# A change to a kernel

A Trainium2 kernel in raw Bass. Each change is traced through the code before it is run; then its result is given, and at the end why.

## The inputs

From the reference program:

~~~python
kernel_name = 'mk_decoder_preln_d1_seqx_r8_5ca915'
~~~

The reference program's inputs, by name, type and shape:

~~~text
x: float32 [8, 256, 128]
ctx_1024: float32 [8, 256, 128]
L0_attn_latent_queries: float32 [1, 64, 16, 8]
L0_attn_W_k: float32 [128, 128]
L0_attn_W_v: float32 [128, 128]
L0_attn_W_g: float32 [1024, 128]
L0_attn_W_p: float32 [128, 128]
L0_xattn_igate_kernel: float32 [384, 4]
L0_xattn_igate_bias: float32 [4]
L0_xattn_fgate_kernel: float32 [384, 4]
L0_xattn_fgate_bias: float32 [4]
L0_xattn_rms_scale: float32 [32]
L0_ffn_gate_w: float32 [8, 128]
L0_ffn_we_gate: float32 [8, 128, 128]
L0_ffn_we_up: float32 [8, 128, 128]
L0_ffn_we_down: float32 [8, 128, 128]
L0_ffn_ws_gate: float32 [256, 128]
L0_ffn_ws_up: float32 [256, 128]
L0_ffn_ws_down: float32 [128, 256]
~~~

## The kernel

This version passes the check below. Parts that the changes do not touch are left out, as marked.

~~~python
from contextlib import ExitStack
import numpy as np
import concourse.bass as bass
from concourse import mybir
ALU = mybir.AluOpType
ACT = mybir.ActivationFunctionType
AX_X = mybir.AxisListType.X
F32 = mybir.dt.float32
BF16 = mybir.dt.bfloat16
U32 = mybir.dt.uint32
F32R = mybir.dt.float32r
B, T, C = 8, 256, 128
P = 128
TT = T // P
NT = B * TT
H, L, D = 16, 64, 8
HP = H // 2
NH, HD = 4, 32
BH = B * NH
E, I = 8, 128
NSH = 2
CAP = 640
BLK = 4
NB = NT // BLK
WV = 2 * D + 1
VCOLS = HP * TT * WV
LN_EPS = 1e-5
RMS_EPS = 1e-6
ATTN_DVE_STEPS = 15
MIX_DVE_STEPS = 8
NEG = -1.0e30
WARM = 16
def constants():
# ... lines 34 to 39 left out
    return {
# ... lines 41 to 43 left out
        "latent_mask": np.tile(latent, (1, 8)).astype(np.float32),
        "causal_mask": np.where(i[:, None] <= i[None, :], 0.0, NEG).astype(np.float32),
        "before": (i[:, None] < i[None, :]).astype(np.float32),
        "expert_ids": np.tile(np.repeat(np.arange(E), NT)[None, :], (P, 1)).astype(np.float32),
    }
class Chain:
    def __init__(self, eng, sem):
        self.eng, self.sem, self.total, self.base, self.k = eng, sem, 0, 0, 0
    def loop(self, t, per):
        self.total += self.k
        self.base, self.per, self.k = self.total + t * per, per, 0
    def end(self, n):
        assert self.k == self.per, f"steps in the loop: {self.k}"
        self.total += n * self.per
        self.base, self.k = self.total, 0
    def count(self, ins):
        self.k += 1
        ins.then_inc(self.sem, 1)
    def wait(self):
        self.eng.wait_ge(self.sem, self.base + self.k)
    def step(self, ins):
        self.count(ins)
        self.wait()
def decoder_layer(nc, a, out):
    scale = 1.0 / float(np.sqrt(D))
    qk_scale = 1.0 / float(np.sqrt(HD))
    with ExitStack() as ctx:
        def sb(name, shape, dt=F32):
            return ctx.enter_context(nc.sbuf_tensor(name, shape, dt))
        def pb(name, shape):
            return ctx.enter_context(nc.psum_tensor(name, shape, F32))
        def sem(name):
            return ctx.enter_context(nc.semaphore(name))
# ... lines 77 to 96 left out
        before, before_b = sb("before_s", [P, P]), sb("before_b", [P, P], BF16)
# ... lines 98 to 106 left out
        ve1, ve2, ve3 = (sb(f"ve{i}", [P, TT]) for i in (1, 2, 3))
        rs1, rs2, rs3 = (sb(f"rs{i}", [P, TT]) for i in (1, 2, 3))
        nb1, nb2, nb3 = (sb(f"nb{i}", [P, TT]) for i in (1, 2, 3))
        xn1, xn2, xn3 = (sb(f"xn{i}", [P, TT, C]) for i in (1, 2, 3))
        xnT, xkT = sb("xnT", [C, T]), sb("xkT", [C, P])
        xn_hi, xn_lo = sb("xn_hi", [C, T], F32R), sb("xn_lo", [C, T], F32R)
# ... lines 113 to 151 left out
        ps3, ps4 = pb("ps3", [P, 512]), pb("ps4", [P, 512])
# ... lines 153 to 164 left out
        var1_v, var2_v, var3_v = sem("var1_v"), sem("var2_v"), sem("var3_v")
        rs1_p, rs2_p, rs3_p = sem("rs1_p"), sem("rs2_p"), sem("rs3_p")
        xn1_a, xn2_a, xn3_a = sem("xn1_a"), sem("xn2_a"), sem("xn3_a")
        kT_v, v_a, gsub_v, ssub_v, at_v, lat_v, wn_v, x1_v = (sem(n) for n in ("kT_v", "v_a", "gsub_v", "ssub_v", "at_v", "lat_v", "wn_v", "x1_v"))
        kkv_v, gt_mm, gT_a, gates_mm, gr_a, flog_a, m_v, em_a, emT_mm, emT_a, cs_v, gi_p, giT_mm, giT_a, neg_v, dif_p = (
            sem(n) for n in ("kkv_v", "gt_mm", "gT_a", "gates_mm", "gr_a", "flog_a", "m_v", "em_a", "emT_mm", "emT_a", "cs_v", "gi_p", "giT_mm", "giT_a", "neg_v", "dif_p"))
        d_mm, qk_mm, d_a, c_v, pv_mm, hs_a, ht_mm = (sem(n) for n in ("d_mm", "qk_mm", "d_a", "c_v", "pv_mm", "hs_a", "ht_mm"))
        var4_v, y_v, y2_p, x2_p, x3_mm, x3_a = (
            sem(n) for n in ("var4_v", "y_v", "y2_p", "x2_p", "x3_mm", "x3_a"))
# ... lines 174 to 192 left out
        GROUPS = (range(0, B - 2), range(B - 2, B))
# ... lines 194 to 217 left out
        def _(pool):
# ... lines 219 to 235 left out
            def scale_bias(var_ready, b, mv, ve, rs, nb, applied, done):
                pool.wait_ge(var_ready, b + 1)
                if isinstance(b, int) and b > 0:
                    pool.wait_ge(applied, b)
                own.count(pool.tensor_tensor(nb, mv[:, :, 0], minus[:], ALU.mult))
                own.step(pool.tensor_tensor(ve, mv[:, :, 1], ln_eps[:], ALU.add))
                own.step(pool.tensor_tensor(rs, ve, mhalf[:, 0:TT], ALU.pow))
                pool.tensor_tensor(nb, nb, rs, ALU.mult).then_inc(done, 1)
            mh4 = mhalf[:].rearrange("p (n h) -> p n h", n=TT)
            def low_part(b):
                pool.wait_ge(xnT_a, b + 1)
                pool.tensor_tensor(xn_lo[:], xnT[:], xn_hi[:].bitcast(F32), ALU.subtract).then_inc(xnlo_p, 1)
            def attn_step(t, front=True, nxt=True, tail=True):
                if front:
                    low_part(t + 1)
                if nxt:
                    scale_bias(var1_v, t + 2, mv1, ve1[:], rs1[:], nb1[:], xn1_a, rs1_p)
                if tail:
                    scale_bias(var2_v, t - 1, mv2, ve2[:], rs2[:], nb2[:], xn2_a, rs2_p)
            scale_bias(var1_v, 0, mv1, ve1[:], rs1[:], nb1[:], xn1_a, rs1_p)
            low_part(0)
# ... lines 257 to 269 left out
            def key_rows(i):
                pool.wait_ge(cs_v, i + 1)
                if i:
                    pool.wait_ge(giT_mm, i)
                pool.tensor_tensor(gi[:], gr[i][0:BH, :], cs[:], ALU.subtract).then_inc(gi_p, 1)
                pool.wait_ge(gi_p, i + 1)
                own.step(pool.tensor_tensor(dif[:], gi[:, P:T], gi[:, 0:P], ALU.subtract))
                own.step(pool.tensor_copy(dif_b[:], dif[:]))
                own.count(pool.tensor_copy(dif3[i][0:BH, :], dif_b[:]))
                own.step(pool.tensor_tensor(dif_r[:], dif[:], dif_b[:], ALU.subtract))
            def key_low(i):
                own.step(pool.tensor_copy(dif_b[:], dif_r[:]))
                own.step(pool.tensor_copy(dif3[i][BH:2 * BH, :], dif_b[:]))
                pool.tensor_tensor(dif3[i][2 * BH:3 * BH, :], dif_r[:], dif_b[:], ALU.subtract).then_inc(dif_p, 1)
                pool.wait_ge(dif_p, i + 1)
# ... lines 285 to 288 left out
            def mix_step(t):
                b = t - 2
                if 0 <= b < B:
                    pool.wait_ge(var4_v, b + 1)
                    own.step(pool.tensor_tensor(ve4[:], v4[:], rms_eps[:], ALU.add))
                    own.step(pool.tensor_tensor(rs4[:], ve4[:], mh4, ALU.pow))
                    pool.wait_ge(y_v, b + 1)
                    pool.tensor_tensor(y2.rearrange("p n (h d) -> p (n h) d", h=NH), y1[:].rearrange("p n (h d) -> p (n h) d", h=NH),
                                       rs4[:].rearrange("p n h -> p (n h)").unsqueeze(2).to_broadcast([P, TT * NH, HD]),
                                       ALU.mult).then_inc(y2_p, 1)
                    pool.wait_ge(y2_p, b + 1)
                    pool.tensor_tensor(x[:, tiles(b), :], x[:, tiles(b), :], y2, ALU.add).then_inc(x2_p, 1)
                if 0 <= t - 3 < B:
                    scale_bias(var3_v, t - 3, mv3[(t - 3) % 2], ve3[:], rs3[:], nb3[:], xn3_a, rs3_p)
            for t in range(B + 3):
                mix_step(t)
# ... lines 305 to 308 left out
            def sum_experts(k, first, experts=E):
                for e in range(1, experts):
                    pool.wait_ge(yw_v, k * E + e + 1)
                    if e > 1:
                        pool.wait_ge(acc_p, k * (E - 1) + e - 1)
                    elif not first:
                        pool.wait_ge(fin_v, k)
                    pool.tensor_tensor(acc[:], acc[:] if e > 1 else yw[0][:], yw[e % 2][:], ALU.add).then_inc(acc_p, 1)
# ... lines 317 to 321 left out
        def _(act):
# ... lines 323 to 327 left out
            def copy_gates(b):
                act.wait_ge(gt_mm, b + 1)
                if isinstance(b, int) and b >= GROUPS[1][0]:
                    act.wait_ge(gates_mm, 1)
                act.copy(gT[:].rearrange("p n (g b h) -> p (n g) b h", g=2, b=B)[:, :, bass.ds(b, 1), :],
                         gates_ps.rearrange("p (a o h) -> p a o h", o=1, h=NH)).then_inc(gT_a, 1)
            def gate_rows(i):
                act.wait_ge(gates_mm, i + 1)
                act.wait_ge(rows_ld, 16 * len(rows_loads))
                act.activation(gr[i][:], group_rows, ACT.Identity, bias=gate_bias[:]).then_inc(gr_a, 1)
            def log_parts(i):
                f = slice(BH, 2 * BH)
                act.wait_ge(gr_a, i + 1)
                own.step(act.activation(f_abs[f, :], gr[i][f, :], ACT.Abs))
                own.step(act.activation(f_exp[f, :], f_abs[f, :], ACT.Exp, scale=-1.0))
                act.activation(f_log[f, :], f_exp[f, :], ACT.Ln, bias=1.0).then_inc(flog_a, 1)
            def exp_m(i):
                act.wait_ge(m_v, i + 1)
                if i:
                    act.wait_ge(emT_mm, i)
                act.activation(em[:], m_row[:], ACT.Exp, scale=-1.0).then_inc(em_a, 1)
            def exp_gates(b, n, first):
                act.wait_ge(gsub_v, 2 * b + n + 1)
                if not first:
                    act.wait_ge(et_mm, 2 * b + n - 1)
                act.activation(g_exp[:, n, :], g_sub[:, n, :], ACT.Exp, scale=scale).then_inc(ge_a, 1)
            def copy_xnT(b):
                act.wait_ge(xn_mm, b + 1)
                act.copy(xkT[:].rearrange("c (n t) -> c n t", n=TT), ps3[:, 0:T].rearrange("c (n t) -> c n t", n=TT)[:, :, 0:L])
                act.copy(xn_hi[:], ps3[:, 0:T])
                act.copy(xnT[:], ps3[:, 0:T]).then_inc(xnT_a, 1)
            def normalise(t, rs, nb, xn, ready, done):
                act.wait_ge(ready, t + 1)
                for n in range(TT):
                    ins = act.activation(xn[:, n, :], x[:, t * TT + n, :], ACT.Identity, bias=nb[:, n:n + 1], scale=rs[:, n:n + 1])
                ins.then_inc(done, 1)
            normalise(0, rs1, nb1, xn1, rs1_p, xn1_a)
            copy_xnT(0)
            act.wait_ge(zero_p, 1)
            def copy_qT(b):
                act.wait_ge(q_mm, b + 1)
                act.copy(qT[:, toks(b)], ps3[:, T:2 * T]).then_inc(qT_a, 1)
            def step(t, front=True, nxt=True, tail=True, q=True):
                if front:
                    act.wait_ge(kT_v, t + 1)
                    if tail:
                        act.wait_ge(at_mm, t)
                    vps = ps3[:, 2 * P:3 * P].rearrange("q (p j) -> q p j", p=HP)
                    va = vaug[:, 0:HP * TT * WV].rearrange("q (p n j) -> q p n j", p=HP, n=TT)
                    act.copy(va[0:64, :, 0, 0:2 * D], vps[0:64])
                    act.copy(va[64:128, :, 1, 0:2 * D], vps[64:128]).then_inc(v_a, 1)
                if q:
                    normalise(t - 2, rs2, nb2, xn2, rs2_p, xn2_a)
                if nxt:
                    normalise(t + 1, rs1, nb1, xn1, rs1_p, xn1_a)
                if front and not tail:
                    exp_gates(t, 0, True)
                if front:
                    act.wait_ge(ssub_v, t + 1)
                    if tail:
                        act.wait_ge(pt_mm, t)
                    act.activation(prob[:], s_sub[:], ACT.Exp, scale=scale).then_inc(p_a, 1)
                if tail:
                    act.wait_ge(wt_mm, t)
                    act.copy(wu[:].rearrange("p g t -> p (g t)"), ps4[:]).then_inc(wu_a, 1)
                if q:
                    copy_qT(t - 2)
                if front and tail:
                    exp_gates(t, 0, False)
                if q:
                    copy_gates(t - 2)
                def copy_pT():
                    act.wait_ge(pt_mm, t + 1)
                    if tail:
                        act.wait_ge(at_mm, t)
                    act.copy(pT[:], ps1[:]).then_inc(pT_a, 1)
                def copy_eT(n, ps):
                    act.wait_ge(et_mm, 2 * t + n + 1)
                    act.copy(eT[:, :, n * P:(n + 1) * P], ps[:].rearrange("p (h t) -> p h t", h=HP)).then_inc(eT_a, 1)
                gates_first = not tail
                if nxt:
                    act.wait_ge(g_mm, 2 * t + 2)
                    copy_xnT(t + 1)
                elif front:
                    copy_pT()
                    gate_rows(0)
                    log_parts(0)
                    exp_gates(t, 1, False)
                if front:
                    if tail:
                        act.wait_ge(wt_mm, t)
                    if gates_first:
                        copy_eT(0, ps0)
                    if nxt:
                        copy_pT()
                    if not gates_first:
                        copy_eT(0, ps0)
                if tail:
                    act.wait_ge(wn_mm, t)
                    act.copy(wnT[:], ps4[:, 0:T]).then_inc(wnT_a, 1)
                if front:
                    if nxt:
                        exp_gates(t, 1, not tail)
                    copy_eT(1, ps2)
            step(0, tail=False, q=False)
            step(1, q=False)
            with act.Fori(2, B - 1) as t:
                step(t)
            step(B - 1, nxt=False)
            def copy_xT(b):
                act.wait_ge(x3_mm, b + 1)
                act.copy(xT[:, toks(b)], ps3[:, 0:T])
                act.copy(x_hi[:, toks(b)], ps3[:, 0:T]).then_inc(x3_a, 1)
            def copy_q_last(b):
                act.wait_ge(q_mm, b + 1)
                act.copy(qT[:, toks(b)], ps3[:, T:2 * T]).then_inc(qT_a, 1)
            def decays(b, h):
                act.wait_ge(d_mm, NH * b + h + 1)
                if b:
                    act.wait_ge(c_v, NH * (b - 1) + h + 1)
                act.wait_ge(giT_a, group_of(b) + 1)
                act.activation(decay[:, h, :], halves(ps0, h)[:, 0:T + P], ACT.Exp, bias=giT[:, NH * b + h:NH * b + h + 1]).then_inc(d_a, 1)
            group_cols = lambda i: slice(NH * GROUPS[i][0], NH * GROUPS[i][-1] + NH)
            def copy_gi(i):
                act.wait_ge(giT_mm, i + 1)
                act.copy(giT[:, group_cols(i)], ps3[:, 2 * T - BH:2 * T][:, group_cols(i)]).then_inc(giT_a, 1)
            def copy_em(i):
                act.wait_ge(emT_mm, i + 1)
                act.copy(emT[:, :, group_cols(i)],
                         ps3[:, T:T + TT * BH].rearrange("p (n r) -> p n r", n=TT)[:, :, group_cols(i)]).then_inc(emT_a, 1)
            def evacuate(b):
                act.wait_ge(pv_mm, b + 1)
                if b:
                    act.wait_ge(ht_mm, b)
                act.activation(hs[:], ps3[:, 0:T], ACT.Identity, scale=rms_c[:])
                act.activation(sqT, ps3[:, 0:T], ACT.Square)
                act.copy(ss, ps3[:, T:2 * T]).then_inc(hs_a, 1)
            def mix_step(t, after=None):
                if 1 <= t <= 2:
                    copy_gates(B - 3 + t)
                if t < B:
                    decays(t, 2)
                    decays(t, 3)
                if t == 2:
                    gate_rows(1)
                if t >= 4:
                    normalise(t - 4, rs3, nb3, xn3, rs3_p, xn3_a)
                if 1 <= t <= B:
                    evacuate(t - 1)
                if t == 2:
                    log_parts(1)
                if t + 1 < B:
                    decays(t + 1, 0)
                    decays(t + 1, 1)
                if after:
                    after()
                if t == 1:
                    copy_q_last(B - 1)
                if t == 4:
                    exp_m(1)
                if t >= 4:
                    copy_xT(t - 4)
                if t == 4:
                    copy_gi(1)
                    copy_em(1)
            exp_m(0)
            copy_gi(0)
            decays(0, 0)
            decays(0, 1)
            act.wait_ge(wt_mm, B)
            act.copy(wu[:].rearrange("p g t -> p (g t)"), ps4[:]).then_inc(wu_a, 1)
            decays(0, 2)
            decays(0, 3)
            normalise(B - 2, rs2, nb2, xn2, rs2_p, xn2_a)
            act.wait_ge(wn_mm, B)
            act.copy(wnT[:], ps4[:, 0:T]).then_inc(wnT_a, 1)
            copy_em(0)
            decays(1, 0)
            decays(1, 1)
            copy_q_last(B - 2)
            normalise(B - 1, rs2, nb2, xn2, rs2_p, xn2_a)
            def silu(n, par):
                act.wait_ge(gu_mm, n + 1)
                if not (isinstance(n, int) and n < 2):
                    act.wait_ge(hh_v, n - 1)
                act.activation(si[par][:], halves(ps0, par), ACT.Silu).then_inc(si_a, 1)
            for t in range(1, B - 1):
                mix_step(t)
            mix_step(B - 1, after=lambda: silu(0, 0))
            mix_step(B, after=lambda: silu(1, 1))
            normalise(B - 3, rs3, nb3, xn3, rs3_p, xn3_a)
            silu(2, 0)
            copy_xT(B - 3)
            silu(3, 1)
            silu(4, 0)
            normalise(B - 2, rs3, nb3, xn3, rs3_p, xn3_a)
            copy_xT(B - 2)
            normalise(B - 1, rs3, nb3, xn3, rs3_p, xn3_a)
            silu(5, 1)
            copy_xT(B - 1)
            act.wait_ge(lsub_v, 1)
            act.activation(lexp, lsub, ACT.Exp).then_inc(lexp_a, 1)
            for n in range(6, NSH * NB):
                silu(n, n % 2)
            with act.Fori(0, NB) as k:
                for e in range(E):
                    silu(routed(k, e), e % 2)
        @block.vector
        def _(dve):
            own = Chain(dve, dve_own)
            tt = dve.tensor_tensor
            def stats(b, bn):
                for n in range(TT):
                    own.count(dve.bn_stats(bn[:, n, :], x[:, b * TT + n, :]))
            def moments(bn, mv, done):
                for n in range(TT):
                    ins = dve.bn_aggr(mv[:, n, :], bn[:, n, :])
                    if n < TT - 1:
                        own.count(ins)
                ins.then_inc(done, 1)
            dve.wait_ge(x0_ld, 16)
            stats(0, bn1)
            own.wait()
            moments(bn1, mv1, var1_v)
            for j in range(2):
                half = slice(512 * j, 512 * j + 512)
                if j == 0:
                    dve.wait_ge(wg_ld, 16)
                dve.tensor_copy(wg_hi[:, half], wg[:, half]).then_inc(wghi_v, 1)
            for j in range(2):
                half = slice(512 * j, 512 * j + 512)
                dve.wait_ge(wghi_v, j + 1)
                tt(wg_lo[:, half], wg[:, half], wg_hi[:, half].bitcast(F32), ALU.subtract).then_inc(wglo_v, 1)
            dve.wait_ge(ident_ld, 16)
            own.step(dve.tensor_copy(ident_b[:], ident[:]))
            eye = ident[:].rearrange("p (h l) -> p h l", h=2)
            own.step(tt(rep_b[:].rearrange("p (h l) -> p h l", h=2), eye[:, 0:1, :].to_broadcast([P, 2, L]),
                        eye[:, 1:2, :].to_broadcast([P, 2, L]), ALU.add))
            dve.wait_ge(mask_ld, 16 * len(mask_loads))
            own.step(dve.tensor_copy(latent_mask_b[:], latent_mask[:]))
            own.step(dve.tensor_copy(causal_b[:], causal[:]))
            own.step(dve.tensor_copy(before_b[:], before[:]))
            dve.tensor_copy(pick_h[:], ident[:].rearrange("p (h d) -> p h d", h=NH)[:, :, 0]).then_inc(const_v, 1)
            dve.tensor_reduce(ones_h[:], ident[:].rearrange("p (h d) -> p h d", h=NH), AX_X, ALU.add).then_inc(const_v, 1)
            for part in range(3):
                dve.tensor_copy(pick[BH * part:BH * part + BH], ident[0:BH, 0:BH]).then_inc(const_v, 1)
            def subtract_max(ps, n_groups, mx, dst, ready, count, used, used_count, done):
                dve.wait_ge(ready, count)
                if used is not None:
                    dve.wait_ge(used, used_count)
                v = ps[:].rearrange("p (g l) -> p g l", g=n_groups)
                own.step(dve.tensor_reduce(mx, v, AX_X, ALU.max))
                tt(dst.rearrange("p (g l) -> p g l", g=n_groups), v, mx.unsqueeze(2).to_broadcast([P, n_groups, L]),
                   ALU.subtract).then_inc(done, 1)
            def keys(b, nxt=True):
                if nxt:
                    stats(b + 1, bn1)
                dve.wait_ge(kv_mm, b + 1)
                if not (isinstance(b, int) and b == 0):
                    dve.wait_ge(s_mm, b)
                own.step(tt(k1[:], ps3[:, 0:P], cos[:], ALU.mult))
                own.step(tt(k2[:], ps3[:, P:2 * P], sin[:], ALU.mult))
                tt(kT[:], k1[:], k2[:], ALU.add).then_inc(kT_v, 1)
                if nxt:
                    moments(bn1, mv1, var1_v)
            def weights(t):
                dve.wait_ge(wtr_mm, t)
                w = ps4[:].rearrange("p (g j) -> p g j", j=32)
                own.step(dve.reciprocal(w_rden[:].rearrange("p (g h) -> p g h", h=2), w[:, :, 2 * D:2 * D + 2]))
                tt(wn[:].rearrange("p n (g h d) -> p (n g) h d", h=2, d=D),
                   w[:, :, 0:2 * D].rearrange("p g (h d) -> p g h d", h=2),
                   w_rden[:].rearrange("p (g h) -> p g h", h=2).unsqueeze(3).to_broadcast([P, TT * HP, 2, D]),
                   ALU.mult).then_inc(wn_v, 1)
            def attn_residual(t):
                dve.wait_ge(pr_mm, t)
                tt(x[:, tiles(t - 1), :], x[:, tiles(t - 1), :], ps4[:, 0:T].rearrange("p (n c) -> p n c", n=TT),
                   ALU.add).then_inc(x1_v, 1)
                dve.wait_ge(x1_v, t)
            def step(t, front=True, nxt=2, tail=True, between=None):
                first = not tail
                if front:
                    if first:
                        subtract_max(ps0, H, g_max[:, 0, :], g_sub[:, 0, :], g_mm, 2 * t + 1,
                                     None if first else ge_a, 2 * t - 1, gsub_v)
                    subtract_max(ps1, 16, s_max[:], s_sub[:], s_mm, t + 1, None if first else p_a, t, ssub_v)
                    if not first:
                        subtract_max(ps0, H, g_max[:, 0, :], g_sub[:, 0, :], g_mm, 2 * t + 1,
                                     None if first else ge_a, 2 * t - 1, gsub_v)
                if tail:
                    weights(t)
                if front:
                    subtract_max(ps2, H, g_max[:, 1, :], g_sub[:, 1, :], g_mm, 2 * t + 2,
                                 None if first else ge_a, 2 * t, gsub_v)
                if between:
                    between()
                if nxt:
                    keys(t + 1, nxt=nxt == 2)
                if front:
                    dve.wait_ge(at_mm, t + 1)
                    av = ps1[:].rearrange("q (p w) -> q p w", p=HP)
                    den = av[:, :, 0:TT * WV].rearrange("q p (n j) -> q p n j", n=TT)[:, :, :, 2 * D]
                    own.step(dve.reciprocal(a_rden[:], den))
                    for h2 in range(2):
                        r = slice(64 * h2, 64 * h2 + 64)
                        chunks = av[r, :, 0:TT * WV].rearrange("q p (n j) -> q p n j", n=TT)
                        ins = tt(a_n[r], chunks[:, :, :, D * h2:D * h2 + D], a_rden[r].unsqueeze(3).to_broadcast([64, HP, TT, D]), ALU.mult)
                        if h2 < 1:
                            own.count(ins)
                    ins.then_inc(at_v, 1)
                if tail:
                    attn_residual(t)
# ... lines 639 to 652 left out
            def scan_rows(i):
                dve.wait_ge(flog_a, i + 1)
                own.step(dve.scalar_tensor_tensor(out=logf[:], in0=gr[i][f, :], scalar=0.0, in1=f_log[f, :],
                                                  op0=ALU.min, op1=ALU.subtract))
                if i:
                    dve.wait_ge(gi_p, i)
                dve.tensor_tensor_scan(cs[:], logf[:], zeros[:], 0.0, ALU.add, ALU.add).then_inc(cs_v, 1)
                if i:
                    dve.wait_ge(em_a, i)
                dve.tensor_tensor_scan(m_row[:], logf[:], gr[i][0:BH, :], -3.0e38, ALU.add, ALU.max).then_inc(m_v, 1)
            def neg_rows(i):
                dve.wait_ge(m_v, i + 1)
                own.count(tt(neg[:, 0:T], cs[:], m_row[:], ALU.subtract))
                own.step(tt(neg[:, T:T + P], cs[:, P:T], m_row[:, P:T], ALU.subtract))
                own.step(dve.tensor_copy(neg3[i][0:BH, :], neg[:]))
                own.step(tt(neg_r[:], neg[:], neg3[i][0:BH, :], ALU.subtract))
            def neg_low(i):
                own.step(dve.tensor_copy(neg3[i][BH:2 * BH, :], neg_r[:]))
                tt(neg3[i][2 * BH:3 * BH, :], neg_r[:], neg3[i][BH:2 * BH, :], ALU.subtract).then_inc(neg_v, 1)
# ... lines 672 to 685 left out
            def first_rows():
                scan_rows(0)
                neg_rows(0)
                neg_low(0)
            step(B - 1, nxt=0, between=first_rows)
            def low_part(b):
                dve.wait_ge(x3_a, b + 1)
                tt(x_lo[:, toks(b)], xT[:, toks(b)], x_hi[:, toks(b)].bitcast(F32), ALU.subtract).then_inc(xlo_v, 1)
            def weigh(b, h):
                dve.wait_ge(qk_mm, b + 1)
                dve.wait_ge(d_a, NH * b + h + 1)
                if b > 1 and h == 0:
                    dve.wait_ge(pv_mm, b - 1)
                dve.scalar_tensor_tensor(out=cc[b % 2][:, h, :], in0=score_bank(h)[:, 0:T + P], scalar=qk_scale,
                                         in1=decay[:, h, :], op0=ALU.mult, op1=ALU.mult).then_inc(c_v, 1)
# ... lines 701 to 715 left out
            def mixed_moments(b):
                dve.wait_ge(x2_p, b + 1)
                stats(b, bn3)
                own.wait()
                if b > 1:
                    dve.wait_ge(rs3_p, b - 1)
                moments(bn3, mv3[b % 2], var3_v)
            def mix_step(t):
                if t < B:
                    for h in range(NH):
                        weigh(t, h)
                if t >= 5:
                    low_part(t - 5)
                if 1 <= t <= B:
                    normaliser(t - 1)
                if t >= 2:
                    mixed_moments(t - 2)
                if t == 2:
                    scan_rows(1)
                if t == 3:
                    neg_rows(1)
                if t == 4:
                    neg_low(1)
# ... lines 739 to 751 left out
            def hidden(n, slot):
                dve.wait_ge(si_a, n + 1)
                if not (isinstance(n, int) and n < 4):
                    dve.wait_ge(dn_mm, n - 3)
                tt(hh[slot], halves(ps1, slot), si[slot % 2], ALU.mult).then_inc(hh_v, 1)
            def add_shared(k):
                dve.wait_ge(dn_mm, NSH * (k + 1))
                dve.wait_ge(xn3_a, min(B, (k + 1) * BLK // TT))
                xb = x[:, k * BLK:(k + 1) * BLK, :]
                tt(xb, xb, halves(ps2, 1).rearrange("p (n c) -> p n c", n=BLK), ALU.add).then_inc(sx_v, 1)
# ... lines 762 to 815 left out
            def places():
                dve.wait_ge(cnt_mm, 1)
                flat = lambda v: v.rearrange("p e n -> p (e n)")
                own.step(dve.tensor_copy(flat(tot), ps4[:, 3 * P:4 * P]))
                own.step(dve.tensor_tensor_scan(flat(pre), flat(carry[:]), flat(tot), 0.0, ALU.mult, ALU.add))
                own.step(tt(flat(pre), flat(pre), flat(tot), ALU.subtract))
                own.step(tt(flat(pos), ps4[:, 2 * P:3 * P], flat(pre), ALU.add))
                dve.scalar_tensor_tensor(out=comb, in0=pos, scalar=float(CAP), in1=ow,
                                         op0=ALU.is_lt, op1=ALU.mult).then_inc(comb_v, 1)
                dve.wait_ge(sx_v, NB)
                dve.wait_ge(comb_v, 1)
            def weighted(k, e, first=False):
                dve.wait_ge(dn_mm, routed(k, e) + 1)
                if not first or e >= 2:
                    dve.wait_ge(acc_p, k * (E - 1) + max(e - 2, 1) if e >= 2 else k * (E - 1))
                tt(yw[e % 2], halves(ps2, e).rearrange("p (n c) -> p n c", n=BLK),
                   comb[:, e, bass.ds(k * BLK, BLK)].unsqueeze(2).to_broadcast([P, BLK, C]), ALU.mult).then_inc(yw_v, 1)
            def finish(k):
                xb = x[:, bass.ds(k * BLK, BLK), :]
                dve.wait_ge(acc_p, (k + 1) * (E - 1))
                tt(xb, xb, acc, ALU.add).then_inc(fin_v, 1)
            def experts(k, first):
                for e in range(0, E, 2):
                    if e or not first:
                        hidden(routed(k, e), e % 4)
                        hidden(routed(k, e + 1), e % 4 + 1)
# ... lines 842 to 846 left out
                    if e:
                        weighted(k, e - 2, first)
                        weighted(k, e - 1, first)
                    elif not first:
                        weighted(k - 1, E - 2)
                        weighted(k - 1, E - 1)
# ... lines 853 to 865 left out
        def _(pe):
            mm = pe.matmul
            def gates_of(b):
                pe.wait_ge(rows_ld, 16 * len(rows_loads))
                pe.wait_ge(kkv_v, 1)
                pe.wait_ge(qT_a, b + 1)
                for n in range(TT):
                    cols = bass.ds(b * T + n * P, P)
                    out_n = gates_ps[:, 2 * NH * n:2 * NH * n + 2 * NH].rearrange("p (g h) -> p g h", g=2)
                    mm(out_n, ctxT[:, cols], gate_cols(kk), start=True, stop=False)
                    ins = mm(out_n, qT[:, cols], gate_cols(kq), start=False, stop=True)
                ins.then_inc(gt_mm, 1)
            def gate_rows(i):
                pe.wait_ge(gT_a, GROUPS[i][-1] + 2)
                for n in range(TT):
                    ins = pe.transpose(ps3[0:2 * BH, n * P:n * P + P], gT[:, n, :], ident[:])
                ins.then_inc(gates_mm, 1)
            def transpose_em(i):
                pe.wait_ge(em_a, i + 1)
                for n in range(TT):
                    ins = pe.transpose(ps3[:, T + n * BH:T + (n + 1) * BH], em[:, n * P:(n + 1) * P], ident[0:BH, 0:BH])
                ins.then_inc(emT_mm, 1)
            def transpose_gi(i):
                pe.wait_ge(gi_p, i + 1)
                pe.transpose(ps3[:, 2 * T - BH:2 * T], gi[:, 0:P], ident[0:BH, 0:BH]).then_inc(giT_mm, 1)
            def transpose_xn(b):
                pe.wait_ge(xn1_a, b + 1)
                for n in range(TT):
                    ins = pe.transpose(ps3[:, n * P:(n + 1) * P], xn1[:, n, :], ident[:])
                ins.then_inc(xn_mm, 1)
# ... lines 896 to 901 left out
            def keys_values(b):
                pe.wait_ge(xnT_a, b + 1)
                mm(ps3[:, 0:P], wk[:], xkT[:], start=True, stop=True)
                mm(ps3[:, P:2 * P], wkr[:], xkT[:], start=True, stop=True)
                mm(ps3[:, 2 * P:3 * P], xkT[:], wv[:], start=True, stop=True).then_inc(kv_mm, 1)
            keys_values(0)
            pe.wait_ge(wglo_v, 2)
            def heads(t, later):
                pe.wait_ge(eT_a, 2 * t)
                pe.wait_ge(lat_v, t)
                if later:
                    pe.wait_ge(x1_v, t - 1)
                for p in range(HP):
                    r = 32 * (p % 4)
                    ins = mm(ps4[r:r + 32, T * (p // 4):T * (p // 4) + T], lat[:, p, :], eT[:, p, :],
                             start=True, stop=True)
                ins.then_inc(wt_mm, 1)
            def transpose_heads(t):
                pe.wait_ge(wu_a, t)
                for n in range(TT):
                    for g in range(2):
                        ins = pe.transpose(ps4[:, (2 * n + g) * P:(2 * n + g + 1) * P], wu[:, g, n * P:(n + 1) * P], ident[:])
                ins.then_inc(wtr_mm, 1)
            def transpose_wn(t):
                pe.wait_ge(wn_v, t)
                for n in range(TT):
                    ins = pe.transpose(ps4[:, n * P:(n + 1) * P], wn[:, n, :], ident[:])
                ins.then_inc(wn_mm, 1)
            def project(t):
                pe.wait_ge(wnT_a, t)
                for n in range(TT):
                    ins = mm(ps4[:, n * P:(n + 1) * P], wnT[:, n * P:(n + 1) * P], wp[:], start=True, stop=True)
                ins.then_inc(pr_mm, 1)
            def transpose_xn2(b):
                pe.wait_ge(xn2_a, b + 1)
                pe.wait_ge(gT_a, b + 1)
                for n in range(TT):
                    ins = pe.transpose(ps3[:, T + n * P:T + n * P + P], xn2[:, n, :], ident[:])
                ins.then_inc(q_mm, 1)
            def step(t, front=True, nxt=True, tail=True, q=True):
                first = not tail
                def gates(n, ps):
                    if not first:
                        pe.wait_ge(eT_a, 2 * t - 1 + n)
                    for j in range(2):
                        for i, (xp, wp_) in enumerate(((xn_hi, wg_hi), (xn_hi, wg_lo), (xn_lo, wg_hi))):
                            ins = mm(ps[:, 512 * j:512 * j + 512], xp[:, n * P:(n + 1) * P], wp_[:, 512 * j:512 * j + 512],
                                     start=(i == 0), stop=(i == 2))
                    ins.then_inc(g_mm, 1)
                if front and first:
                    pe.wait_ge(xnlo_p, t + 1)
                    gates(0, ps0)
                if front:
                    pe.wait_ge(kT_v, t + 1)
                    if first:
                        pe.wait_ge(const_v, 5)
                        pe.wait_ge(zero_p, 1)
                        pe.wait_ge(attn_ld, 16 * len(attn_loads))
                    if not first:
                        pe.wait_ge(at_v, t)
                    sides = [(ps1[:, 512 * i:512 * i + 512], slice(64 * i, 64 * i + 64)) for i in range(2)]
# ... lines 963 to 968 left out
                    ins.then_inc(s_mm, 1)
                if front and not first:
                    pe.wait_ge(xnlo_p, t + 1)
                    gates(0, ps0)
                if tail:
                    heads(t, q)
                if q:
                    pe.wait_ge(v_a, t + 1)
                    transpose_xn2(t - 2)
                if front:
                    gates(1, ps2)
                if tail:
                    transpose_heads(t)
                if q and not nxt:
                    gates_of(t - 2)
                if nxt:
                    if q:
                        pe.wait_ge(qT_a, t - 1)
                    else:
                        pe.wait_ge(v_a, t + 1)
                    transpose_xn(t + 1)
                if q and nxt:
                    gates_of(t - 2)
                def transpose_gates(n, ps):
                    pe.wait_ge(ge_a, 2 * t + n + 1)
                    for p in range(HP):
                        ins = pe.transpose(ps[:, p * P:(p + 1) * P], g_exp[:, n, p * P:(p + 1) * P], ident[:])
                    ins.then_inc(et_mm, 1)
                gates_first = first
                if front:
                    if gates_first:
                        transpose_gates(0, ps0)
                    pe.wait_ge(p_a, t + 1)
                    for p in range(HP):
                        ins = pe.transpose(ps1[:, p * P:(p + 1) * P], prob[:, p * P:(p + 1) * P], ident[:])
                    ins.then_inc(pt_mm, 1)
                    if not nxt:
                        gate_rows(0)
                    if not gates_first:
                        transpose_gates(0, ps0)
                if tail:
                    transpose_wn(t)
                if nxt:
                    keys_values(t + 1)
                if front:
                    pe.wait_ge(pT_a, t + 1)
                    for p in range(HP):
                        w = p * TT * WV
                        ins = mm(ps1[:, p * P:p * P + TT * WV], pT[:, p * P:(p + 1) * P], vaug[:, w:w + TT * WV], start=True, stop=True)
                    ins.then_inc(at_mm, 1)
                if tail:
                    project(t)
                if front:
                    transpose_gates(1, ps2)
            step(0, tail=False, q=False)
            step(1, q=False)
            for t in range(2, B - 1):
                step(t)
            step(B - 1, nxt=False)
            def decay_logs(b, h):
                if b or h > 1:
                    pe.wait_ge(d_a, NH * b + h - 1)
                g, r, d = group_of(b), pick[:, NH * b + h:NH * b + h + 1].to_broadcast([3 * BH, P]), halves(ps0, h)
                if b == GROUPS[g][0] and h == 0:
                    pe.wait_ge(neg_v, g + 1)
                    pe.wait_ge(dif_p, g + 1)
                mm(d[:, 0:T + P], r, neg3[g][:], start=True, stop=True)
                mm(d[:, T:T + P], dif3[g][:], r, start=False, stop=True, skip_group_check=True)
                corners = d[:, 0:T + P].rearrange("p (n t) -> p n t", t=P)[:, 0:TT + 1:TT, :]
                mm(corners, ident_b[:], causal_b[:].unsqueeze(1).to_broadcast([P, TT, P]), start=False, stop=True,
                   skip_group_check=True).then_inc(d_mm, 1)
            def scores(b):
                if b:
                    pe.wait_ge(c_v, NH * b)
                for n in range(TT):
                    for h in range(NH):
                        rows = slice(HD * h, HD * h + HD)
                        cols = slice(0, T) if n == 0 else slice(T, T + P)
                        ins = mm(score_bank(h)[:, cols], ctxT[rows, b * T + n * P:b * T + n * P + P], qT[rows, b * T + n * P:(b + 1) * T],
                                 start=(n == 0), stop=True, skip_group_check=True)
                ins.then_inc(qk_mm, 1)
            def weigh_values(b):
                pe.wait_ge(c_v, NH * (b + 1))
                if b == 0:
                    pe.wait_ge(val_ld, 16)
                    pe.wait_ge(gT_a, B)
                elif b == 1:
                    pe.wait_ge(gr_a, 2)
                elif b == 4:
                    pe.wait_ge(emT_a, 2)
                elif b > 4:
                    pe.wait_ge(x3_a, b - 3)
                for src, col in ((vall, 0), (None, T)):
                    for n in range(TT):
                        for h in range(NH):
                            rows = slice(HD * h, HD * h + HD)
                            w = ones_f[:] if src is None else src[:, b * TT + n, rows]
                            m_ = cc[b % 2][:, h, 0:T] if n == 0 else cc[b % 2][:, h, T:T + P]
                            ins = mm(ps3[rows, col + n * P:col + T], w, m_, start=(n == 0 and col == 0), stop=True, skip_group_check=True)
                ins.then_inc(pv_mm, 1)
            def transpose_mixed(b):
                pe.wait_ge(hs_a, b + 1)
                if b == 0:
                    pe.wait_ge(x1_v, B)
                else:
                    pe.wait_ge(y_v, b)
                if b >= 4:
                    pe.wait_ge(x3_a, b - 3)
                    logits(b - 4)
                for n in range(TT):
                    pe.transpose(ps4[:, n * P:(n + 1) * P], hs[:, n * P:(n + 1) * P], ident[:])
                for i, (src, sel) in enumerate(((ss, pick_h), (sqT, ones_h))):
                    for n in range(TT):
                        o = T + (i * TT + n) * NH
                        ins = mm(ps4[:, o:o + NH], src[:, n * P:(n + 1) * P], sel[:], start=True, stop=True, skip_group_check=True)
                ins.then_inc(ht_mm, 1)
            def logits(b):
                if b == 0:
                    pe.wait_ge(exp_ld, 16 * len(exp_loads))
                for n in range(b * TT, b * TT + TT):
                    ins = mm(ps4[:, 3 * P + n * E:3 * P + n * E + E], xT[:, n * P:(n + 1) * P], gate_w[:, 0:E],
                             start=True, stop=True, skip_group_check=True)
                return ins
            def transpose_xn3(b):
                pe.wait_ge(xn3_a, b + 1)
                pe.wait_ge(hs_a, min(B, b + 4))
                if b:
                    pe.wait_ge(x3_a, b)
                for n in range(TT):
                    ins = pe.transpose(ps3[:, n * P:(n + 1) * P], xn3[:, n, :], ident[:])
                ins.then_inc(x3_mm, 1)
            def mix_step(t, after=None):
                if t < B:
                    scores(t)
                    if 1 <= t <= 2:
                        gates_of(B - 3 + t)
                    decay_logs(t, 2)
                    decay_logs(t, 3)
                if t == 2:
                    gate_rows(1)
                    decay_logs(t + 1, 0)
                    decay_logs(t + 1, 1)
                if 1 <= t <= B:
                    weigh_values(t - 1)
                if t != 2 and t + 1 < B:
                    decay_logs(t + 1, 0)
                    decay_logs(t + 1, 1)
                if after:
                    after()
                if 1 <= t <= B:
                    transpose_mixed(t - 1)
                if t == 1:
                    transpose_xn2(B - 1)
                if t == 4:
                    transpose_gi(1)
                    transpose_em(1)
                if t >= 4:
                    transpose_xn3(t - 4)
            transpose_gi(0)
            pe.wait_ge(eT_a, 2 * B - 1)
            decay_logs(0, 0)
            decay_logs(0, 1)
            heads(B, True)
            pe.wait_ge(at_v, B)
            pe.wait_ge(eT_a, 2 * B)
            scores(0)
            pe.wait_ge(giT_a, 1)
            transpose_em(0)
            transpose_heads(B)
            decay_logs(0, 2)
            decay_logs(0, 3)
            transpose_wn(B)
            decay_logs(1, 0)
            decay_logs(1, 1)
            project(B)
            pe.wait_ge(emT_a, 1)
            transpose_xn2(B - 2)
            for t in range(1, B - 1):
                mix_step(t)
            def up(n, e, k):
                par = e % 2
                if not (isinstance(n, int) and n < 2):
                    pe.wait_ge(si_a, n - 1)
                    pe.wait_ge(hh_v, n - 1)
                xh, xl = (v[:, bass.ds(k * BLK * P, BLK * P)] for v in (x_hi, x_lo))
                for ps, (hi, lo) in zip((ps0, ps1), we_parts):
                    for i, (w, cols) in enumerate(((hi, xh), (hi, xl), (lo, xh))):
                        ins = mm(halves(ps, par), w[:, e, :], cols, start=(i == 0), stop=(i == 2))
                ins.then_inc(gu_mm, 1)
            def down(n, e, slot, ps, add=False):
                pe.wait_ge(hh_v, n + 1)
                for m in range(BLK):
                    ins = mm(ps[:, m * P:(m + 1) * P], hh[slot][:, m * P:(m + 1) * P], we_d[:, e, :],
                             start=(m == 0 and not add), stop=True, skip_group_check=True)
                ins.then_inc(dn_mm, 1)
            def shared_down(k, js=range(NSH)):
                if k and js[0] == 0:
                    pe.wait_ge(sx_v, k)
                for j in js:
                    down(NSH * k + j, E + j, (NSH * k + j) % 4, halves(ps2, 1), add=j > 0)
            pe.wait_ge(exp_ld, 16 * len(exp_loads))
            pe.wait_ge(we_p, 2)
            def first_up():
                pe.wait_ge(xlo_v, BLK // TT)
                pe.wait_ge(c_v, NH * B - 3)
                pe.wait_ge(d_a, NH * B - 1)
                up(0, E, 0)
            def second_up():
                pe.wait_ge(d_a, NH * B)
                up(1, E + 1, 0)
            mix_step(B - 1, after=first_up)
            mix_step(B, after=second_up)
            pe.wait_ge(xlo_v, 2 * BLK // TT)
            up(2, E, 1)
            shared_down(0)
            transpose_xn3(B - 3)
            pe.wait_ge(y_v, B)
            logits(B - 4)
            up(3, E + 1, 1)
            pe.wait_ge(xlo_v, 3 * BLK // TT)
            up(4, E, 2)
            shared_down(1)
            transpose_xn3(B - 2)
            logits(B - 3)
            up(5, E + 1, 2)
            transpose_xn3(B - 1)
            logits(B - 2)
            shared_down(2, [0])
            pe.wait_ge(x3_a, B)
            logits(B - 1).then_inc(lg_mm, 1)
            pe.wait_ge(xlo_v, B)
            up(6, E, 3)
            shared_down(2, [1])
            up(7, E + 1, 3)
            up(routed(0, 0), 0, 0)
            shared_down(NB - 1)
            def count_before():
                pe.wait_ge(ohb_v, 1)
                ohf = ohb[:].rearrange("p e n -> p (e n)")
                mm(ps4[:, 2 * P:3 * P], before_b[:], ohf, start=True, stop=True)
                mm(ps4[:, 3 * P:4 * P], ones_b[:], ohf, start=True, stop=True).then_inc(cnt_mm, 1)
            def routed_down(k, e, first=False):
                if not first or e >= 2:
                    pe.wait_ge(yw_v, k * E + e - 1)
                elif e == 1:
                    pe.wait_ge(sx_v, NB)
                down(routed(k, e), e, e % 4, halves(ps2, e))
            def experts(k, first):
                for e in range(0, E, 2):
                    if e or not first:
                        up(routed(k, e), e, k)
                    up(routed(k, e + 1), e + 1, k)
                    if first and e == 2:
                        count_before()
                    if e:
                        routed_down(k, e - 2, first)
                        routed_down(k, e - 1, first)
                    elif not first:
                        routed_down(k - 1, E - 2)
                        routed_down(k - 1, E - 1)
            experts(0, True)
            with pe.Fori(1, NB) as k:
                experts(k, False)
            routed_down(NB - 1, E - 2)
            routed_down(NB - 1, E - 1)
def kernel(x, ctx_1024, L0_attn_latent_queries, L0_attn_W_k, L0_attn_W_v, L0_attn_W_g, L0_attn_W_p,
           L0_xattn_igate_kernel, L0_xattn_igate_bias, L0_xattn_fgate_kernel, L0_xattn_fgate_bias,
           L0_xattn_rms_scale, L0_ffn_gate_w, L0_ffn_we_gate, L0_ffn_we_up, L0_ffn_we_down,
           L0_ffn_ws_gate, L0_ffn_ws_up, L0_ffn_ws_down):
    import concourse.bacc as bacc
    from concourse.bass_utils import run_bass_kernel_spmd
    con = np.ascontiguousarray
    latents = np.asarray(L0_attn_latent_queries)[0]
    qblk = np.zeros((H, D, HP, 2, L), np.float32)
    for h in range(H):
        qblk[h, :, h // 2, h % 2, :] = latents[:, h, :].T
    wkT = np.asarray(L0_attn_W_k).T
    swap = np.arange(C) ^ 1
    ik, fk = np.asarray(L0_xattn_igate_kernel), np.asarray(L0_xattn_fgate_kernel)
    def gate_kernel(part):
        g = np.zeros((C, B, 2, B, NH), np.float32)
        for b in range(B):
            g[:, b, 0, b, :] = ik[part * C:(part + 1) * C]
            g[:, b, 1, b, :] = fk[part * C:(part + 1) * C]
        return g.reshape(C, B, 2 * BH)
    gate_w = np.zeros((C, 96), np.float32)
    gate_w[:, 0:E] = np.asarray(L0_ffn_gate_w).T
    def experts(routed, shared, down):
        r, s = np.asarray(routed), np.asarray(shared)
        s = s.reshape(C, NSH, I).transpose(1, 0, 2) if down else s.reshape(NSH, I, C)
        return con(np.concatenate([r, s]).transpose(2, 0, 1))
    arrays = {
# ... lines 1261 to 1265 left out
        "gate_bias": con(np.concatenate([np.tile(L0_xattn_igate_bias, B), np.tile(L0_xattn_fgate_bias, B)])[:, None]),
        "rms": con(np.broadcast_to(np.tile(L0_xattn_rms_scale, NH), (P, TT, C))),
# ... lines 1268 to 1274 left out
    ins = {n: nc.dram_tensor(f"in_{n}", v.shape, mybir.dt.from_np(v.dtype), kind="ExternalInput").ap() for n, v in arrays.items()}
    out = nc.dram_tensor("out", (B, T, C), F32, kind="ExternalOutput").ap()
# ... lines 1277 to 1280 left out
~~~

## The check

Each version is built for the chip and then run in the instruction-level simulator with its race detector on. The run must end, and the outputs must be finite and agree with the reference within bounds. A version can fail by a data race, a semaphore race, a deadlock, NaN or inf, wrong values, a read of memory that it has not written, or a refusal by the build. The simulator fills memory that was never written with NaN and refuses most reads of bytes that still belong to an earlier tile.

## Change 1, to the kernel above

~~~diff
--- before.py
+++ after.py
@@ -465,31 +465,35 @@
             def mix_step(t, after=None):
                 if 1 <= t <= 2:
                     copy_gates(B - 3 + t)
+                if t == 1:
+                    normalise(B - 1, rs2, nb2, xn2, rs2_p, xn2_a)
+                if t >= 3:
+                    evacuate(t - 1)
                 if t < B:
                     decays(t, 2)
                     decays(t, 3)
                 if t == 2:
                     gate_rows(1)
-                if t >= 4:
-                    normalise(t - 4, rs3, nb3, xn3, rs3_p, xn3_a)
-                if 1 <= t <= B:
+                if t < 3:
                     evacuate(t - 1)
                 if t == 2:
                     log_parts(1)
-                if t + 1 < B:
-                    decays(t + 1, 0)
-                    decays(t + 1, 1)
-                if after:
-                    after()
-                if t == 1:
-                    copy_q_last(B - 1)
-                if t == 4:
-                    exp_m(1)
                 if t >= 4:
                     copy_xT(t - 4)
                 if t == 4:
                     copy_gi(1)
                     copy_em(1)
+                if t + 1 < B:
+                    decays(t + 1, 0)
+                    decays(t + 1, 1)
+                if 3 <= t < B:
+                    normalise(t - 3, rs3, nb3, xn3, rs3_p, xn3_a)
+                if after:
+                    after()
+                if t == 1:
+                    copy_q_last(B - 1)
+                if t == 3:
+                    exp_m(1)
             exp_m(0)
             copy_gi(0)
             decays(0, 0)
@@ -505,7 +509,6 @@
             decays(1, 0)
             decays(1, 1)
             copy_q_last(B - 2)
-            normalise(B - 1, rs2, nb2, xn2, rs2_p, xn2_a)
             def silu(n, par):
                 act.wait_ge(gu_mm, n + 1)
                 if not (isinstance(n, int) and n < 2):
@@ -1098,32 +1101,37 @@
                     ins = pe.transpose(ps3[:, n * P:(n + 1) * P], xn3[:, n, :], ident[:])
                 ins.then_inc(x3_mm, 1)
             def mix_step(t, after=None):
+                if t >= 3:
+                    weigh_values(t - 1)
                 if t < B:
                     scores(t)
-                    if 1 <= t <= 2:
+                    if t < 3:
                         gates_of(B - 3 + t)
                     decay_logs(t, 2)
                     decay_logs(t, 3)
                 if t == 2:
                     gate_rows(1)
                     decay_logs(t + 1, 0)
+                if t < 3:
+                    weigh_values(t - 1)
+                    if t == 1:
+                        decay_logs(t + 1, 0)
                     decay_logs(t + 1, 1)
-                if 1 <= t <= B:
-                    weigh_values(t - 1)
-                if t != 2 and t + 1 < B:
-                    decay_logs(t + 1, 0)
-                    decay_logs(t + 1, 1)
-                if after:
-                    after()
-                if 1 <= t <= B:
-                    transpose_mixed(t - 1)
-                if t == 1:
-                    transpose_xn2(B - 1)
                 if t == 4:
                     transpose_gi(1)
                     transpose_em(1)
                 if t >= 4:
                     transpose_xn3(t - 4)
+                if t < 3 or not after:
+                    transpose_mixed(t - 1)
+                if 3 <= t < B - 1:
+                    decay_logs(t + 1, 0)
+                    decay_logs(t + 1, 1)
+                if after:
+                    after()
+                    transpose_mixed(t - 1)
+                if t == 1:
+                    transpose_xn2(B - 1)
             transpose_gi(0)
             pe.wait_ge(eT_a, 2 * B - 1)
             decay_logs(0, 0)
~~~

### Trace

1. The hunks, in order.
 - ACT `mix_step`: adds `normalise(B - 1, rs2...)` at t=1. `evacuate(t-1)` moves to the front for t>=3. `copy_xT`, `copy_gi(1)` and `copy_em(1)` move before `decays(t+1, ...)`. `normalise(t-3, rs3...)` replaces `normalise(t-4, ...)` and stops at t=7. `exp_m(1)` moves from t=4 to t=3. Touches ps3, ps0, hs, sqT, ss, em, xn3, hs_a, d_a, x3_a, giT_a, emT_a, em_a, xn3_a.
 - ACT prologue: drops the `normalise(B - 1, rs2...)` call.
 - PE `mix_step`: `weigh_values(t-1)` moves first for t>=3. `transpose_gi(1)`, `transpose_em(1)` and `transpose_xn3(t-4)` move before `transpose_mixed(t-1)`. `decay_logs(t+1, ...)` moves later for 3<=t<7. Touches ps3, ps4, ps0's bank halves, pv_mm, ht_mm, x3_mm, giT_mm, emT_mm, d_mm.

2. New orders by hand.
 - PE t=1: scores(1), gates_of(6), decay_logs(1,2),(1,3), weigh_values(0), decay_logs(2,0),(2,1), transpose_mixed(0), transpose_xn2(7).
 - PE t=2: scores(2), gates_of(7), decay_logs(2,2),(2,3), gate_rows(1), decay_logs(3,0), weigh_values(1), decay_logs(3,1), transpose_mixed(1).
 - PE t=3: weigh_values(2), scores(3), decay_logs(3,2),(3,3), transpose_mixed(2), decay_logs(4,0),(4,1).
 - PE t=4: weigh_values(3), scores(4), decay_logs(4,2),(4,3), transpose_gi(1), transpose_em(1), transpose_xn3(0), transpose_mixed(3), decay_logs(5,0),(5,1).
 - ACT t=3: evacuate(2), decays(3,2),(3,3), decays(4,0),(4,1), normalise(0), exp_m(1).
 - ACT t=4: evacuate(3), decays(4,2),(4,3), copy_xT(0), copy_gi(1), copy_em(1), decays(5,0),(5,1), normalise(1).

3. Does the moved `normalise(B - 1, rs2...)` starve anything? It now runs after `copy_gates(6)`, which waits gt_mm>=7. `gates_of(6)` needs qT_a>=7, raised by `copy_q_last(B - 2)` in the prologue. Its reader `transpose_xn2(7)` is the last item of PE t=1, and `copy_q_last(7)` is the last item of ACT t=1. `decays(1,2)` now sits behind it either way, as it did when the call stood in the prologue. No cycle in the printed lines.

4. Are counts in order for `normalise(t-3)`? Calls at t=3..7 give b=0..4, and after `mix_step(B)` the code calls `normalise(B - 3...)`, which is b=5, then 6 and 7. All eight occur once. normalise(0) at t=3 needs rs3_p>=1. That comes from `scale_bias(var3_v, 0, ...)`, after DVE's `mixed_moments(0)` at t=2, which needs x2_p>=1, y_v>=1 and ht_mm>=1 from PE t=1. Progress is possible.

5. Is ps3 safe when `weigh_values` goes first? At t=3, weigh_values(2) overwrites ps3 columns 0:512 after transpose_mixed(1), which waited `hs_a, b + 1` = 2. At t=4, weigh_values(3) follows transpose_mixed(2), hs_a>=3. At t=5, weigh_values(4) waits emT_a>=2, and copy_em(1) follows copy_xT(0) on ScalarE. At t=6, weigh_values(5) waits x3_a>=2. Each earlier read is covered.

6. Is ps3 safe under the moved transposes at t=4? Writer one is `pe.transpose(ps3[:, 2 * T - BH:2 * T], gi[:, 0:P], ...)`, columns 480:512. Writer two is `transpose_em`, columns 256:320. The earlier reader is evacuate(3): `act.copy(ss, ps3[:, T:2 * T]).then_inc(hs_a, 1)`, columns 256:512, plus two reads of 0:256. evacuate(3) starts on `act.wait_ge(pv_mm, b + 1)` = 4, raised by weigh_values(3), the first item of PE t=4. In the old order `transpose_mixed(3)` stood before `transpose_gi(1)` and carried `pe.wait_ge(hs_a, b + 1)` = 4. In the new order it stands after. What other wait on PE between weigh_values(3) and transpose_gi(1) is met only after evacuate(3)?

7. The candidates.
 - scores(4): `c_v, NH * b` = 16. That is DVE weigh(3, 3), which needs d_a>=16, from decays(3,3) at ACT t=3, before evacuate(3).
 - decay_logs(4,2): d_a>=17. decay_logs(4,3): d_a>=18. These come from decays(4,0) and (4,1), which ACT t=3 issues before evacuate(3). The counts 19 and 20, which do follow evacuate(3), are not awaited here.
 - transpose_gi(1): `gi_p, i + 1` = 2.
 - transpose_em(1): `em_a, i + 1` = 2, from exp_m(1), now at the end of ACT t=3, again before evacuate(3). At its old place in ACT t=4 it followed evacuate(3), so both moves remove cover.

8. Could gi_p=2 stand behind evacuate(3)? The Pool call of `key_rows(1)` is in left-out lines (after the printed loop head or near it). Its own waits are cs_v>=2, from scan_rows(1) at DVE t=2, and giT_mm>=1. Neither involves evacuate(3). evacuate(3) signals only hs_a, and the printed waits on hs_a belong to PE. Of the later ScalarE signals, Pool itself first waits for xn3_a>=2, in `scale_bias(var3_v, 2, ...)` at Pool t=5. That Pool step first waits `y_v, b + 1` = 4, which needs ht_mm=4 from transpose_mixed(3), now behind transpose_gi(1) on PE. So if key_rows(1) were placed that late, the result would be a deadlock and not an order. At an earlier place, gi_p=2 gives no order against evacuate(3).

9. What follows: the PE transposes into columns 480:512 and 256:320 and the ScalarE reads of 256:512 of the same bank are unordered. `transpose_xn3(0)` does wait `hs_a, min(B, b + 4)` = 4, but it comes after both transposes. The Trainium skill's PSUM page says a TensorE write and a ScalarE read in one bank and quadrant at once is a collision, even at disjoint columns. Here the bytes overlap too, so `ss` could also pick up transposed gate rows.

10. Later trips. At t=5, transpose_xn3(1) waits hs_a>=5 for evacuate(4), which needs ht_mm>=4 from transpose_mixed(3) at t=4. At t=7, xn3(3) waits hs_a>=7, then first_up waits d_a>=31 from decays(7,2), issued before ACT reaches `silu(0, 0)`. At t=8, xn3(4) waits hs_a>=8, and evacuate(7) needs ht_mm>=7 from transpose_mixed(6) at the end of PE t=7. These close, and no deadlock appears on the printed lines.

11. Weighing. Only t=4 is open: the hs_a>=4 wait that guarded ps3 moved below `transpose_gi(1)` and `transpose_em(1)`. The missing order does not depend on timing, so a race detector should report it, ahead of any wrong number. An unseen item is where Pool calls key_rows(1), and step 8 shows no placement that supplies the order. The forecast is a data race on ps3 between ScalarE's evacuate(3) and these PE transposes.

Verdict before the run: it fails with a data race (chance of passing: 6 in 100).

### Result

The version failed with a data race.

~~~text
PsumBankConflict: PSUM bank conflict (core 0): PE WRITE(ps3) and the earlier Activation READ(ps3) both use PSUM bank 6, partitions 0-31, and nothing orders them: the earlier instruction is Activation instruction #198 and engine PE is only synchronized with Activation instructions through #193.
Prior Instruction I-868 : ACT Activation out=[dt.float32@latent_mask_s_set:[[512, 128], [1, 256]]] in=[dt.float32@ps3_set:[[512, 128], [1, 256]], 0, 1, 0] func=ActivationFunctionType.Square 
Current Instruction I-3104 :  PE Matmult wait:S[gi_p]>=2 out=[dt.float32@ps3_set+480:[[512, 128], [1, 32]]] in=[dt.float32@ident_s_set:[[128, 32], [1, 32]], dt.float32@gi_set:[[256, 32], [1, 128]]] start_tensor_calc=True stop_tensor_calc=True is_transpose=True tile_size=(32, 128) tile_position=(0, 0)  update:S[giT_mm]++1
~~~

## Trying a fix

Steps 6 to 9 found it: PE I-3104, `transpose_gi(1)` at `ps3_set+480`, waits only `gi_p` at 2. Activation #198, I-868, is the `Square` of `evacuate(3)` in bank 6, while PE is synchronized through #193. PE needs `hs_a` at 4 before both transposes.

~~~diff
--- before.py
+++ after.py
@@ -1119,4 +1119,5 @@
                     decay_logs(t + 1, 1)
                 if t == 4:
+                    pe.wait_ge(hs_a, t)
                     transpose_gi(1)
                     transpose_em(1)
~~~

At t = 4 the wait is for 4, signalled by the last read of `evacuate(3)`, so both transposes follow all its ps3 reads. `evacuate(3)` needs `pv_mm` at 4 from the preceding `weigh_values(3)` and `ht_mm` at 3 from the previous trip, so no cycle arises. No count or space changes. The remaining risk is a second fault in the other moved lines or in left-out aliases; the printed counts close, which makes passing likely. Chance of passing: 88 in 100.

The patched version passed the check.

The pass confirms that `pe.wait_ge(hs_a, t)` supplies the missing order and brings no deadlock; the patched version was not run on a chip. It cures the fault and keeps the change's reordering. PE gives up only the freedom to run the two transposes beside `evacuate(3)`, and `transpose_xn3(0)` waits for the same count next. By the printed lines (not run), placing both transposes after `transpose_xn3(0)` is no repair on its own: its `x3_mm` signal releases `copy_xT(0)`, whose reads of ps3 nothing would then order against the two transposes' writes to the same bank.

## Why change 1 failed

The rule that decides the case is on the Trainium skill's PSUM page: a TensorE write and a ScalarE read must not meet in one bank and quadrant, even at disjoint columns. Before the change, the `hs_a` wait inside `transpose_mixed(3)` protected both transposes, because PE reached it first.

A chip could be harmed (not run): that page says such a meeting raises `PSUM_COLLISION`.

The trace in hindsight. Steps 6 and 7 decided it, and their printed values hold: columns 480:512 and 256:320, `c_v` 16, `d_a` 17 and 18, `em_a` 2. Step 9 stresses the overlapping `ss` read, while the message names the `Square` read of columns 0:256, which step 6 had listed. Step 8 could not see where `key_rows(1)` is called but argued that no place supplies the order; the message bears it out, since the reported transpose had waited for `gi_p` at 2. Steps 4 and 10 also leaned on the left-out `normaliser`; the pass of the patched version supports their finding of no deadlock.

To carry over. When a change reorders PE calls that share a PSUM bank, list the waits inside each call that moved later, and check that each access now ahead of it is still ordered, directly or through other engines, after the other engine's earlier accesses in the same bank and quadrants.
